# A change to a kernel

A Trainium2 kernel in Tile for eight cores. Each change is traced through the code before it is run; then its result is given, and at the end why.

## The inputs

From the reference program:

~~~python
kernel_name = 'mk_seq_preln_d1_jaxref_r8_b5619e'
_drawn_inputs = setup_float32
def setup_float32(seed: int=0):
    np.random.seed(seed)
    _w = jnp.asarray
    def _L0_attn_setup():
        import jax, jax.numpy as jnp
        import numpy as np
        NUM_HEADS = 16
        key = jax.random.key(0)
        ks = jax.random.split(key, 9)
        B, S, D = (2, 256, 256)
        scale = 1.0 / np.sqrt(D).astype(np.float32)
        x = jax.random.normal(ks[0], (B, S, D), jnp.float32)
        wq = jax.random.normal(ks[1], (D, D), jnp.float32) * scale
        wk = jax.random.normal(ks[2], (D, D), jnp.float32) * scale
        wv = jax.random.normal(ks[3], (D, D), jnp.float32) * scale
        wo = jax.random.normal(ks[4], (D, D), jnp.float32) * scale
        bq = jax.random.normal(ks[5], (D,), jnp.float32) * 0.02
        bk = jax.random.normal(ks[6], (D,), jnp.float32) * 0.02
        bv = jax.random.normal(ks[7], (D,), jnp.float32) * 0.02
        bo = jax.random.normal(ks[8], (D,), jnp.float32) * 0.02
        return {'x': x, 'wq': wq, 'bq': bq, 'wk': wk, 'bk': bk, 'wv': wv, 'bv': bv, 'wo': wo, 'bo': bo}
    _L0_attn_in = _L0_attn_setup()
    def _L0_ffn_setup():
        import jax, jax.numpy as jnp
        import numpy as np
        NUM_EXPERTS = 64
        TOP_K = 8
        HIDDEN = 256
        INTER = 128
        key = jax.random.key(0)
        k1, k2, k3, k4 = jax.random.split(key, 4)
        scale = 1.0 / np.sqrt(HIDDEN)
        hidden_states = jax.random.normal(k1, (4, 256, HIDDEN), dtype=jnp.float32)
        gate_w = jax.random.normal(k2, (NUM_EXPERTS, HIDDEN), dtype=jnp.float32) * scale
        w13 = jax.random.normal(k3, (NUM_EXPERTS, 2 * INTER, HIDDEN), dtype=jnp.float32) * scale
        w2 = jax.random.normal(k4, (NUM_EXPERTS, HIDDEN, INTER), dtype=jnp.float32) * (1.0 / np.sqrt(INTER))
        return {'hidden_states': hidden_states, 'gate_w': gate_w, 'w13': w13, 'w2': w2}
    _L0_ffn_in = _L0_ffn_setup()
    _d = {'L0_attn_x': _L0_attn_in['x'], 'L0_attn_wq': _L0_attn_in['wq'], 'L0_attn_bq': _L0_attn_in['bq'], 'L0_attn_wk': _L0_attn_in['wk'], 'L0_attn_bk': _L0_attn_in['bk'], 'L0_attn_wv': _L0_attn_in['wv'], 'L0_attn_bv': _L0_attn_in['bv'], 'L0_attn_wo': _L0_attn_in['wo'], 'L0_attn_bo': _L0_attn_in['bo'], 'L0_ffn_gate_w': _L0_ffn_in['gate_w'], 'L0_ffn_w13': _L0_ffn_in['w13'], 'L0_ffn_w2': _L0_ffn_in['w2']}
    _x0 = _d['L0_attn_x']
    _d['L0_attn_x'] = jax.random.normal(jax.random.fold_in(jax.random.key(0), 1), (8, 256, 256), dtype=_x0.dtype)
    del _x0
    return _d
def setup_float32(seed=0):
    import zlib
    import numpy as np
    out = dict(_drawn_inputs(seed))
    spreads = {}
    factors = {'L0_attn_bq': 8.0, 'L0_attn_bk': 8.0, 'L0_attn_bv': 2.694, 'L0_attn_bo': 2.777}
    for name, (base, spread) in spreads.items():
        noise = np.random.default_rng([zlib.crc32(name.encode()), seed]).standard_normal(out[name].shape)
        drawn = base * np.exp(spread * noise) if base else spread * noise
        out[name] = jnp.asarray(drawn.astype(out[name].dtype))
    for name, factor in factors.items():
        out[name] = (out[name] * factor).astype(out[name].dtype)
    return out
def setup_inputs():
    return {k: jnp.asarray(v).astype(jnp.bfloat16) for k, v in setup_float32(0).items()}
~~~

## The kernel

This version passes the check below.

~~~python
import concourse.bass as bass
import concourse.tile as tile
from concourse import mybir
from concourse.masks import make_identity
from contextlib import ExitStack
ALL = ("core_a", "core_b", "hbm")
GROUPS = [list(range(8))]
BF = mybir.dt.bfloat16
F32 = mybir.dt.float32
I32 = mybir.dt.int32
AF = mybir.ActivationFunctionType
OP = mybir.AluOpType
AX = mybir.AxisListType
ENG = {mybir.EngineType.PE, mybir.EngineType.Activation, mybir.EngineType.DVE}
CAP = 32
OVT = 32
KOV = 3
def input_shard_spec():
    return {"L0_attn_x": (ALL, None, None)}
def kernel(tc: tile.TileContext, ins: dict, outs: list) -> None:
    nc = tc.nc
    out = outs[0]
    x_d = ins["L0_attn_x"]
    w13_d = ins["L0_ffn_w13"].ap()
    w2_d = ins["L0_ffn_w2"].ap()
    with ExitStack() as es:
        one = es.enter_context(tc.sbuf_pool(name="one", bufs=1))
        work = es.enter_context(tc.sbuf_pool(name="work", bufs=2))
        hp = es.enter_context(tc.sbuf_pool(name="hp", bufs=8))
        psum = es.enter_context(tc.psum_pool(name="psum", bufs=2))
        def pb_(name, dt=F32, tag="b", bufs=6):
            return psum.tile([128, 512 if dt == F32 else 1024], dt, name=name, tag=tag, bufs=bufs)
        def pl_(name, dt=F32):
            return pb_(name, dt, "l", 2)
        def T(shape, dt, name):
            return one.tile(shape, dt, name=name)
        def vcopy(o, i):
            nc.vector.tensor_copy(o, i)
        def acopy(o, i):
            nc.scalar.copy(out=o, in_=i)
        nc.scalar.preload_act_table_set("natural_log_exp_and_others")
        x_sb = T([128, 2, 256], BF, "x_sb")
        wqk = T([128, 2, 2, 256], BF, "wqk")
        wvo = T([128, 2, 2, 256], BF, "wvo")
        brow = T([1, 4, 256], BF, "brow")
        gw = T([64, 256], BF, "gw")
        w13 = T([128, 8, 2, 256], BF, "w13")
        w2 = T([128, 8, 2, 128], BF, "w2")
        wload = lambda n: ins["L0_attn_" + n].ap().rearrange("(t p) d -> p t d", p=128)
        nc.sync.dma_start(out=x_sb[:], in_=x_d[0].rearrange("(t p) d -> p t d", p=128))
        nc.scalar.dma_start(out=wqk[:, 0], in_=wload("wq"))
        pid = nc.sync.partition_id()
        nc.scalar.dma_start(out=wqk[:, 1], in_=wload("wk"))
        for i, n in enumerate(("bq", "bk")):
            nc.scalar.dma_start(out=brow[:, i], in_=ins["L0_attn_" + n][:].unsqueeze(0))
        nc.sync.dma_start(out=wvo[:, 0], in_=wload("wv"))
        for h in range(2):
            nc.sync.dma_start(out=w13[:, 4 * h:4 * h + 4],
                              in_=w13_d[bass.ds(pid * 8 + 4 * h, 4)].rearrange("e (g p) h -> p e g h", p=128))
        nc.sync.dma_start(out=wvo[:, 1], in_=wload("wo"))
        nc.sync.dma_start(out=w2[:], in_=w2_d[bass.ds(pid * 8, 8)].rearrange("e (p t) i -> p e t i", t=2))
        eps = T([128, 1], F32, "eps")
        nc.gpsimd.memset(eps[:], 1e-5)
        ident = T([128, 128], BF, "ident")
        make_identity(nc, ident[:])
        wqkT = T([128, 2, 2, 16, 32], BF, "wqkT")
        bpad = T([1, 2, 16, 32], BF, "bpad")
        ones = T([128, 128], BF, "ones")
        nc.gpsimd.memset(ones[:], 1.0)
        wz = T([128, 512], BF, "wz")
        nc.vector.memset(wz[:], 0.0)
        nc.vector.memset(wqkT[:], 0.0)
        nc.vector.memset(bpad[:], 0.0)
        cmask = T([128, 128], BF, "cmask")
        nc.gpsimd.affine_select(out=cmask[:], in_=ones[:], compare_op=OP.is_ge, fill=0.0, base=0,
                                pattern=[[1, 128]], channel_multiplier=-1)
        vaug = T([128, 2, 16, 17], BF, "vaug")
        for i, n in ((2, "bv"), (3, "bo")):
            nc.gpsimd.dma_start(out=brow[:, i], in_=ins["L0_attn_" + n][:].unsqueeze(0))
        nc.gpsimd.dma_start(out=gw[:], in_=ins["L0_ffn_gate_w"][:, :])
        nc.gpsimd.memset(vaug[:, :, :, 16:17], 1.0)
        iota1 = T([128, 32], BF, "iota1")
        nc.gpsimd.iota(iota1[:], pattern=[[1, 32]], base=1, channel_multiplier=0, allow_small_or_imprecise_dtypes=True)
        iota4 = T([128, 32, 4], BF, "iota4")
        nc.gpsimd.iota(iota4[:], pattern=[[1, 32], [0, 4]], base=1, channel_multiplier=0, allow_small_or_imprecise_dtypes=True)
        revp = T([1, 64], F32, "revp")
        nc.gpsimd.iota(revp[:], pattern=[[1, 64]], base=1, channel_multiplier=0, allow_small_or_imprecise_dtypes=True)
        xn = T([128, 2, 256], BF, "xn")
        xnT = T([128, 2, 256], BF, "xnT")
        wvoT = T([128, 2, 2, 256], BF, "wvoT")
        bcol = T([128, 8], F32, "bcol")
        qkT = T([128, 2, 4, 256], BF, "qkT")
        pT = T([128, 16, 384], BF, "pT")
        x1 = T([128, 2, 256], F32, "x1")
        xn2 = T([128, 2, 256], BF, "xn2")
        xn2T = T([128, 2, 256], BF, "xn2T")
        gwT = T([128, 2, 64], BF, "gwT")
        w13T = T([128, 2, 8, 256], BF, "w13T")
        w2T = T([128, 8, 256], BF, "w2T")
        attn = T([128, 2, 256], BF, "attn")
        attnT = T([128, 2, 256], BF, "attnT")
        def tps(ps, srcs, width=128):
            for i, s in enumerate(srcs):
                nc.tensor.transpose(ps[: s.shape[1], width * i:width * i + s.shape[0]], s,
                                    ident[: s.shape[0], : s.shape[0]])
        def quad(src):
            return [src[:, t, 128 * k:128 * k + 128] for k in range(2) for t in range(2)]
        def transpose_act(src, dst, engs):
            for t in range(2):
                ps = pb_("tp", BF)
                tps(ps, [src[:, t, 128 * k:128 * k + 128] for k in range(2)])
                engs[t](dst[:, :, 128 * t:128 * t + 128], ps[:, 0:256].rearrange("p (k c) -> p k c", k=2))
        def heat(n):
            if n:
                heater = pb_("heater")
            for i in range(n):
                nc.tensor.matmul(heater[:], lhsT=wz[:, 0:128], rhs=wz[:], start=True, stop=True)
        def ln_bn(st, x, t):
            nc.vector.bn_stats(out=st[:, t], in_=x[:, t, :])
        def ln_new():
            return work.tile([128, 2, 6], F32, name="st", tag="st")
        def ln_stats(st, nmr=None):
            mv = work.tile([128, 2, 2], F32, name="mv", tag="mv")
            rs = work.tile([128, 2], F32, name="rs", tag="rs")
            for t in range(2):
                nc.vector.bn_aggr(out=mv[:, t], in_=st[:, t])
            if nmr is not None:
                nc.gpsimd.tensor_scalar(nmr[:], mv[:, 1, 0:1], -1.0, None, op0=OP.mult)
            nc.scalar.activation(rs[:], mv[:, :, 1], AF.Ln, bias=eps[:])
            nc.scalar.activation(rs[:], rs[:], AF.Exp, scale=-0.5)
            return mv, rs
        def ln_apply(x, o, mv, rs):
            for t in range(2):
                nc.vector.tensor_scalar(o[:, t, :], x[:, t, :], mv[:, t, 0:1], rs[:, t:t + 1], op0=OP.subtract, op1=OP.mult)
        def bias_cols():
            pb = pb_("pb")
            for i in range(8):
                nc.tensor.matmul(pb[:, i:i + 1],
                                 lhsT=bpad[:, i // 4, 4 * (i % 4):4 * (i % 4) + 4, :].rearrange("p h d -> p (h d)"),
                                 rhs=ones[0:1, 0:1], start=True, stop=True)
            vcopy(bcol[:], pb[:, 0:8])
        def proj(g):
            pq = [pl_("pq"), pl_("pk")]
            for w in range(2):
                for k in range(2):
                    nc.tensor.matmul(pq[w][:, 0:256],
                                     lhsT=wqkT[:, w, k, 4 * g:4 * g + 4, :].rearrange("p h d -> p (h d)"),
                                     rhs=xnT[:, k], start=(k == 0), stop=(k == 1))
            nc.vector.tensor_scalar(qkT[:, 0, g], pq[0][:, 0:256], bcol[:, g:g + 1], None, op0=OP.add)
            if g == 0:
                nc.scalar.activation(qkT[:, 1, g], pq[1][:, 0:256], AF.Identity, bias=bcol[:, 4 + g:5 + g])
            else:
                nc.vector.tensor_scalar(qkT[:, 1, g], pq[1][:, 0:256], bcol[:, 4 + g:5 + g], None, op0=OP.add)
        def wvo_prep(w, eng):
            ps = pb_("tpv", BF)
            tps(ps, quad(wvo[:, w]))
            eng(wvoT[:, w].rearrange("p k c -> p (k c)"), ps[:, 0:512])
        def vproj(t):
            pv = pb_("pv")
            nc.tensor.matmul(pv[:, 0:256], lhsT=ones[0:1, :], rhs=brow[:, 2], start=True, stop=False)
            for k in range(2):
                nc.tensor.matmul(pv[:, 0:256], lhsT=xnT[:, k, 128 * t:128 * t + 128], rhs=wvoT[:, 0, k], start=False, stop=(k == 1))
            vcopy(vaug[:, t, :, 0:16], pv[:, 0:256].rearrange("p (h d) -> p h d", d=16))
        w13b = [(e, g, k) for e in range(8) for k in range(2) for g in range(2)]
        def wprep_t(i):
            ps = pb_("tpw", BF)
            if i < 4:
                tps(ps, [w13[:, e, g, 128 * k:128 * k + 128] for e, g, k in w13b[8 * i:8 * i + 8]])
            elif i < 6:
                tps(ps, [w2[:, e, t] for e in range(4 * i - 16, 4 * i - 12) for t in range(2)])
            else:
                tps(ps, [gw[:, 128 * k:128 * k + 128] for k in range(2)], width=64)
            return ps
        def wprep_e(i, ps, eng):
            if i < 4:
                eng(w13T[:, :, 2 * i:2 * i + 2, :].rearrange("p k e c -> p e k c"),
                    ps[:].rearrange("p (e k c) -> p e k c", e=2, k=2))
            elif i < 6:
                eng(w2T[:, 4 * i - 16:4 * i - 12, :].rearrange("p e c -> p (e c)"), ps[:])
            else:
                eng(gwT[:].rearrange("p k c -> p (k c)"), ps[:, 0:128])
        def wprep_h(i, ps, h, eng):
            if i < 4:
                eng(w13T[:, :, 2 * i + h, :], ps[:, 512 * h:512 * h + 512].rearrange("p (k c) -> p k c", k=2))
            else:
                e = 4 * i - 16 + 2 * h
                eng(w2T[:, e:e + 2, :].rearrange("p e c -> p (e c)"), ps[:, 512 * h:512 * h + 512])
        def wprep(i, eng):
            wprep_e(i, wprep_t(i), eng)
        def scores(g, js=range(4)):
            for j in js:
                ps = pb_("sc")
                b = 32 * j
                nc.tensor.matmul(ps[:, 0:256], lhsT=qkT[b:b + 32, 1, g, 0:128], rhs=qkT[b:b + 32, 0, g, :],
                                 start=True, stop=True, tile_position=(b, 0))
                nc.tensor.matmul(ps[:, 256:384], lhsT=qkT[b:b + 32, 1, g, 128:256], rhs=qkT[b:b + 32, 0, g, 128:256],
                                 start=True, stop=True, tile_position=(b, 0))
                nc.scalar.activation(pT[:, 4 * g + j, :], ps[:, 0:384], AF.Exp, scale=0.25)
        def masks(g, eng=nc.vector):
            for h0 in (4 * g, 4 * g + 2):
                diag = pT[:, h0:h0 + 2, :].rearrange("p h (b c) -> p h b c", c=128)[:, :, 0::2, :]
                eng.tensor_mul(diag, diag, cmask[:].unsqueeze(1).unsqueeze(1).to_broadcast([128, 2, 2, 128]))
        def pvm(g, po):
            for h in range(4 * g, 4 * g + 4):
                c = 17 * h
                nc.tensor.matmul(po[0][:, c:c + 17], lhsT=pT[:, h, 0:128], rhs=vaug[:, 0, h, :], start=True, stop=True)
            for h in range(4 * g, 4 * g + 4):
                c = 17 * h
                nc.tensor.matmul(po[1][:, c:c + 17], lhsT=pT[:, h, 128:256], rhs=vaug[:, 0, h, :], start=True, stop=False)
                nc.tensor.matmul(po[1][:, c:c + 17], lhsT=pT[:, h, 256:384], rhs=vaug[:, 1, h, :], start=False, stop=True)
        rec = T([128, 2, 16], F32, "rec")
        def residual(t):
            pps = pb_("pp%d" % t)
            nc.tensor.matmul(pps[:, 0:256], lhsT=ones[0:1, :], rhs=brow[:, 3], start=True, stop=False)
            nc.tensor.matmul(pps[:, 0:256], lhsT=ident[:], rhs=x_sb[:, t], start=False, stop=False)
            return pps
        def normalize(po, t):
            pr = po[t][:, 0:272].rearrange("p (h d) -> p h d", d=17)
            nc.vector.reciprocal(rec[:, t], pr[:, :, 16])
            nc.vector.tensor_mul(attn[:, t].rearrange("p (h d) -> p h d", d=16), pr[:, :, 0:16],
                                 rec[:, t].unsqueeze(2).to_broadcast([128, 16, 16]))
        def tp2(src, dst, t, eng):
            ps = pb_("tp", BF)
            tps(ps, [src[:, t, 128 * k:128 * k + 128] for k in range(2)])
            eng(dst[:, :, 128 * t:128 * t + 128], ps[:, 0:256].rearrange("p (k c) -> p k c", k=2))
        def oproj(pps, st, t):
            o = pps[:, 0:256]
            for k in range(2):
                nc.tensor.matmul(o, lhsT=attnT[:, k, 128 * t:128 * t + 128], rhs=wvoT[:, 1, k], start=False, stop=(k == 1))
            nc.vector.bn_stats(out=st[:, t], in_=o)
        S = T([128, 2, 2, 8, 32, 4], BF, "S")
        Sc = T([128, 2, 2, 8, 32, 4], BF, "Sc")
        ST = T([128, 2, 2, 8, 128], BF, "ST")
        PC = [(t, g) for t in range(2) for g in range(2)]
        snd = {p: T([128, 8, 2, 128], BF, "snd%d%d" % p) for p in PC}
        rcv = {p: T([128, 8, 2, 16, 2, 4], BF, "rcv%d%d" % p) for p in PC}
        ret = {p: T([128, 8, 256], BF, "ret%d%d" % p) for p in PC}
        rr = {p: T([128, 8, 256], BF, "rr%d%d" % p) for p in PC}
        y = T([128, 2, 256], BF, "y")
        every = [T([128, 8, 256], BF, "every%d" % t) for t in range(2)]
        A2A = "R P S F -> S P R F"
        AG = "R P F -> S P R F"
        def spread(src, t, g):
            return src[:, t].rearrange("p (r g j) -> p g r j", g=2, j=4)[:, g].unsqueeze(2).to_broadcast([128, 8, 32, 4])
        def slots(t, g, hs=(0, 8)):
            a, b = hs
            nc.vector.tensor_tensor(S[:, t, g, a:b], spread(posm, t, g)[:, a:b],
                                    iota4[:].unsqueeze(1).to_broadcast([128, b - a, 32, 4]), op=OP.is_equal)
        def gather_mm(t, g, engs):
            for h in range(2):
                for k in range(2):
                    ps = pb_("pgx")
                    nc.tensor.matmul(ps[:], lhsT=xn2[:, t, 128 * k:128 * k + 128],
                                     rhs=S[:, t, g, 4 * h:4 * h + 4].rearrange("p r c j -> p (r c j)"), start=True, stop=True)
                    engs[2 * h + k](snd[t, g][:, 4 * h:4 * h + 4, k], ps[:].rearrange("p (r s) -> p r s", r=4))
        good = T([128, 2, 2, 16], BF, "good")
        gcnt = T([1, 1], I32, "gcnt")
        def check_mark(t):
            nc.gpsimd.tensor_scalar(good[:, 0, t], rec[:, t], 1e-30, None, op0=OP.is_ge)
            nc.gpsimd.tensor_scalar(good[:, 1, t], rec[:, t], 1e20, None, op0=OP.is_le)
        def check_sums():
            pc = pl_("pc")
            nc.tensor.matmul(pc[0:1, 0:64], lhsT=ones[:, 0:1], rhs=good[:].rearrange("p a t h -> p (a t h)"), start=True, stop=True)
            with nc.allow_low_precision("integer counts"):
                nc.vector.tensor_reduce(gcnt[:], pc[0:1, 0:64], axis=AX.X, op=OP.add)
        call = T([128, 2, 64], BF, "call")
        msk = T([128, 2, 64], BF, "msk")
        posm = T([128, 2, 64], BF, "posm")
        m8 = T([128, 2, 8], F32, "m8")
        zp = T([128, 2, 64], F32, "zp")
        ex = T([128, 2, 64], F32, "ex")
        nm = T([128, 2], F32, "nm")
        sm = T([128, 2], F32, "sm")
        rc = T([128, 2], F32, "rc")
        te = lambda ap: ap.rearrange("p t e -> p (t e)")
        def ln2(st, mv, rs, t):
            nc.vector.bn_aggr(out=mv[:, t], in_=st[:, t])
            nc.scalar.activation(rs[:, t:t + 1], mv[:, t, 1:2], AF.Ln, bias=eps[:])
            nc.scalar.activation(rs[:, t:t + 1], rs[:, t:t + 1], AF.Exp, scale=-0.5)
        def logits(t):
            p = pl_("pl")
            for k in range(2):
                nc.tensor.matmul(p[:, 0:64], lhsT=xn2T[:, k, 128 * t:128 * t + 128], rhs=gwT[:, k], start=(k == 0), stop=(k == 1))
            return p
        def top_max(p, t):
            nc.vector.max(out=m8[:, t], in_=p[:, 0:64])
        def top_rest(p, t):
            nc.vector.match_replace(out=zp[:, t], in_to_replace=m8[:, t], in_values=p[:, 0:64], imm_value=-3.0e38)
        def top_mask(p, t):
            nc.vector.tensor_tensor(msk[:, t], zp[:, t], p[:, 0:64], op=OP.not_equal)
            pp = pb_("ppos")
            nc.tensor.matmul(pp[:, 0:64], lhsT=cmask[:], rhs=msk[:, t], start=True, stop=True)
            return pp
        def place(pp, t):
            nc.vector.tensor_mul(posm[:, t], pp[:, 0:64], msk[:, t])
        def softmax(p, t):
            nc.gpsimd.tensor_scalar(nm[:, t:t + 1], m8[:, t, 0:1], -1.0, None, op0=OP.mult)
            nc.scalar.activation(ex[:, t], p[:, 0:64], AF.Exp, bias=nm[:, t:t + 1], accum_out=sm[:, t:t + 1])
            nc.gpsimd.tensor_mul(ex[:, t], ex[:, t], msk[:, t])
        warm = T([1, 1], F32, "warm")
        def weights():
            nc.vector.reciprocal(rc[:], sm[:])
            nc.vector.tensor_mul(call[:], ex[:], rc[:].unsqueeze(2).to_broadcast([128, 2, 64]))
        def tail(po, first=False):
            st = ln_new()
            mv = work.tile([128, 2, 2], F32, name="mv", tag="mv")
            rs = work.tile([128, 2], F32, name="rs", tag="rs")
            pps = [residual(0)]
            for t in range(2):
                normalize(po, t)
                if first:
                    check_mark(t)
            if first:
                wprep(6, acopy)
            tp2(attn, attnT, 0, acopy)
            if first:
                p2 = wprep_t(2)
            tp2(attn, attnT, 1, acopy)
            oproj(pps[0], st, 0)
            pps.append(residual(1))
            ln2(st, mv, rs, 0)
            oproj(pps[1], st, 1)
            if first:
                check_sums()
                wprep_h(2, p2, 0, acopy)
            ln2(st, mv, rs, 1)
            for t in range(2):
                nc.vector.tensor_scalar(xn2[:, t, :], pps[t][:, 0:256], mv[:, t, 0:1], rs[:, t:t + 1], op0=OP.subtract, op1=OP.mult)
            if first:
                heat(2)
            tp2(xn2, xn2T, 0, vcopy)
            for t in range(2):
                acopy(x1[:, t], pps[t][:, 0:256])
            if first:
                wprep_h(2, p2, 1, acopy)
        with tc.manual_schedule(engines=ENG):
            heat(7)
            pw = []
            for w in range(2):
                ps = pb_("wtp", BF)
                tps(ps, quad(wqk[:, w]))
                pw.append(ps[:, 0:512].rearrange("p (a b) -> p a b", a=4))
            def wevac(w, k, eng):
                eng(wqkT[:, w, k, :, 0:16], pw[w][:, 2 * k:2 * k + 2].rearrange("p t (h d) -> p (t h) d", d=16))
            st = ln_new()
            for t in range(2):
                ln_bn(st, x_sb, t)
            mv, rs = ln_stats(st)
            ln_apply(x_sb, xn, mv, rs)
            wevac(0, 0, acopy)
            wevac(0, 1, acopy)
            vcopy(bpad[:, :, :, 0:16], brow[:, 0:2].rearrange("p w (h d) -> p w h d", d=16))
            wevac(1, 0, vcopy)
            transpose_act(xn, xnT, [acopy, vcopy])
            wevac(1, 1, acopy)
            bias_cols()
            proj(0)
            wvo_prep(0, vcopy)
            heat(1)
            scores(0, (0, 1))
            proj(1)
            scores(0, (2, 3))
            vproj(0)
            scores(1, (0, 1))
            proj(2)
            scores(1, (2, 3))
            vproj(1)
            scores(2, (0, 1))
            proj(3)
            masks(0, nc.gpsimd)
            scores(2, (2, 3))
            masks(1, nc.gpsimd)
            wprep(0, vcopy)
            scores(3, (0, 1))
            po = [pl_("po0"), pl_("po1")]
            pvm(0, po)
            scores(3, (2, 3))
            masks(2)
            pvm(1, po)
            wvo_prep(1, acopy)
            pvm(2, po)
            masks(3)
            wprep(1, acopy)
            pvm(3, po)
            tail(po, True)
        ngood = nc.values_load(gcnt[0:1, 0:1], min_val=0, max_val=8192)
        with tc.If(ngood < 8192):
            mx = T([128, 2, 4], F32, "mx")
            mpad = T([128, 2, 128], BF, "mpad")
            nc.vector.memset(mpad[:], 0.0)
            pos = T([128, 2, 272], F32, "pos")
            with tc.For_i(0, 4, 1) as g:
                qg, kg = qkT[:, 0, bass.ds(g, 1)], qkT[:, 1, bass.ds(g, 1)]
                qs, ks = T([128, 256], BF, "qs"), T([128, 256], BF, "ks")
                vcopy(qs[:].unsqueeze(1), qg)
                vcopy(ks[:].unsqueeze(1), kg)
                for j in range(4):
                    b = 32 * j
                    for t in range(2):
                        nk = 128 * (t + 1)
                        ps = pb_("fsc")
                        sc = work.tile([128, 256], F32, name="fs", tag="fs")
                        nc.tensor.matmul(ps[:, 0:nk], lhsT=qs[b:b + 32, 128 * t:128 * t + 128], rhs=ks[b:b + 32, 0:nk],
                                         start=True, stop=True, tile_position=(b, 0))
                        vcopy(sc[:, 0:nk], ps[:, 0:nk])
                        nc.gpsimd.affine_select(out=sc[:, nk - 128:nk], in_=sc[:, nk - 128:nk], compare_op=OP.is_ge, fill=-3.0e38,
                                                base=0, pattern=[[-1, 128]], channel_multiplier=1)
                        nc.vector.tensor_reduce(mx[:, t, j:j + 1], sc[:, 0:nk], axis=AX.X, op=OP.max)
                nc.vector.tensor_scalar(mpad[:, :, 16::32], mx[:], -1.0, None, op0=OP.mult)
                ps = pb_("mtp", BF)
                tps(ps, [mpad[:, t] for t in range(2)])
                nc.vector.tensor_add(qs[:], qs[:], ps[:, 0:256])
                for j in range(4):
                    nc.gpsimd.affine_select(out=ks[32 * j:32 * j + 32], in_=ks[32 * j:32 * j + 32],
                                            compare_op=OP.not_equal, fill=1.0, base=-16, pattern=[[0, 256]], channel_multiplier=1)
                pe = T([128, 4, 384], BF, "pe")
                vg = T([128, 2, 4, 17], BF, "vg")
                vcopy(vg[:], vaug[:, :, bass.ds(g * 4, 4), :])
                pg = [pl_("pg0"), pl_("pg1")]
                for j in range(4):
                    ps = pb_("fe")
                    b, c = 32 * j, 17 * j
                    nc.tensor.matmul(ps[:, 0:256], lhsT=ks[b:b + 32, 0:128], rhs=qs[b:b + 32, :], start=True, stop=True,
                                     tile_position=(b, 0))
                    nc.tensor.matmul(ps[:, 256:384], lhsT=ks[b:b + 32, 128:256], rhs=qs[b:b + 32, 128:256],
                                     start=True, stop=True, tile_position=(b, 0))
                    nc.scalar.activation(pe[:, j], ps[:, 0:384], AF.Exp, scale=0.25)
                    for d in (0, 256):
                        nc.gpsimd.affine_select(out=pe[:, j, d:d + 128], in_=pe[:, j, d:d + 128], compare_op=OP.is_ge, fill=0.0,
                                                base=0, pattern=[[1, 128]], channel_multiplier=-1)
                    nc.tensor.matmul(pg[0][:, c:c + 17], lhsT=pe[:, j, 0:128], rhs=vg[:, 0, j], start=True, stop=True)
                    nc.tensor.matmul(pg[1][:, c:c + 17], lhsT=pe[:, j, 128:256], rhs=vg[:, 0, j], start=True, stop=False)
                    nc.tensor.matmul(pg[1][:, c:c + 17], lhsT=pe[:, j, 256:384], rhs=vg[:, 1, j], start=False, stop=True)
                for t in range(2):
                    vcopy(pos[:, t, bass.ds(g * 68, 68)], pg[t][:, 0:68])
            tail([pos[:, 0], pos[:, 1]])
        Sd = T([128, 8, 32, 4], BF, "Sd")
        om = T([128, 2, 64], BF, "om")
        cov = T([128, 2, 64], BF, "cov")
        ot = T([128, 2], BF, "ot")
        rkm = T([128, 2], BF, "rkm")
        So = T([128, 2, OVT], BF, "So")
        SoT = T([OVT, 2, 128], BF, "SoT")
        icnt = T([1, 1], I32, "icnt")
        ind = T([1, 64], F32, "ind")
        key = T([1, 64], F32, "key")
        top = T([1, 8], F32, "top")
        eid = T([1, KOV], I32, "eid")
        pick = T([1, KOV, 64], BF, "pick")
        xo = T([128, 2, OVT], BF, "xo")
        co = T([64, OVT], BF, "co")
        sel = T([64, KOV, 128], BF, "sel")
        w13o = [T([128, 2, 256], BF, "w13o%d" % k) for k in range(KOV)]
        w2o = [T([128, 2, 128], BF, "w2o%d" % k) for k in range(KOV)]
        woT = [T([128, 6, 128], BF, "woT%d" % k) for k in range(KOV)]
        oh = T([128, KOV, OVT], BF, "oh")
        orow = T([OVT, 256], BF, "orow")
        ENG2 = ENG | {mybir.EngineType.Pool}
        with tc.collective(replica_groups=GROUPS, sems=10,
                           shared_outs=[rcv[p][:] for p in PC] + [rr[p][:] for p in PC] + [e[:] for e in every]) as cc:
            def send(i, dst, src, whole=None, **kw):
                inc = cc.remote_dma_broadcast_einops(dst, src, remote_sem=cc.sems[i], **kw)
                cc.wait_inc(cc.sems[i], inc, acquire=[whole if whole is not None else dst])
            def slots_c(t, g, eng=nc.vector):
                eng.tensor_tensor(Sc[:, t, g], S[:, t, g], spread(call, t, g), op=OP.mult)
            def slots_p(t, g, a):
                sub = Sd[:, a:a + 4]
                nc.gpsimd.tensor_tensor(sub, spread(posm, t, g)[:, a:a + 4],
                                        iota4[:].unsqueeze(1).to_broadcast([128, 4, 32, 4]), op=OP.subtract)
                nc.gpsimd.tensor_scalar(S[:, t, g, a:a + 4], sub, 0.0, None, op0=OP.is_equal)
            def gather_send(t, g):
                send(2 * t + g, rcv[t, g][:].rearrange("p r k a b j -> p r (k a b j)"),
                     snd[t, g][:].rearrange("p r a b -> p r (a b)"), rearrange=A2A)
            def gather(t, g, engs):
                gather_mm(t, g, engs)
                gather_send(t, g)
            def over_mark():
                nc.vector.tensor_scalar(om[:], posm[:], float(CAP), None, op0=OP.is_gt)
                nc.vector.tensor_reduce(ot[:], om[:], axis=AX.X, op=OP.max)
                nc.vector.tensor_mul(cov[:], call[:], om[:])
            def over_rank():
                prk, pcs = pl_("prk"), pl_("pcs")
                nc.tensor.matmul(prk[:, 0:2], lhsT=cmask[:], rhs=ot[:], start=True, stop=False, skip_group_check=True)
                nc.tensor.matmul(prk[:, 1:2], lhsT=ones[:], rhs=ot[:, 0:1], start=False, stop=True, skip_group_check=True)
                nc.tensor.matmul(pcs[0:1, 0:128], lhsT=ones[:, 0:1], rhs=te(om[:]), start=True, stop=True)
                for t in range(2):
                    nc.tensor.matmul(pcs[0:1, 128:129], lhsT=ones[:, 0:1], rhs=ot[:, t:t + 1], start=(t == 0), stop=(t == 1))
                nc.vector.tensor_reduce(ind[:], pcs[0:1, 0:128].rearrange("p (t e) -> p e t", t=2), axis=AX.X, op=OP.add)
                nc.vector.tensor_mul(rkm[:], prk[:, 0:2], ot[:])
                nc.vector.scalar_tensor_tensor(key[:], ind[:], 0.0, revp[:], op0=OP.is_gt, op1=OP.mult)
                nc.vector.tensor_tensor(So[:], rkm[:].unsqueeze(2).to_broadcast([128, 2, OVT]),
                                        iota1[:, 0:OVT].unsqueeze(1).to_broadcast([128, 2, OVT]), op=OP.is_equal)
                nc.vector.max(out=top[:], in_=key[:])
                nc.vector.tensor_scalar(eid[:], top[:, 0:KOV], -1.0, 0.0, op0=OP.add, op1=OP.max)
                nc.vector.tensor_tensor(pick[:], key[:].unsqueeze(1).to_broadcast([1, KOV, 64]),
                                        top[:, 0:KOV].unsqueeze(2).to_broadcast([1, KOV, 64]), op=OP.is_equal)
                with nc.allow_low_precision("integer counts"):
                    nc.vector.scalar_tensor_tensor(icnt[:], pcs[0:1, 128:129], float(OVT), top[:, KOV:KOV + 1],
                                                   op0=OP.is_gt, op1=OP.add)
            def over_load():
                _, evs = nc.values_load_multi_w_load_instructions(eid[:], engines=[mybir.EngineType.SP], min_val=0, max_val=63)
                for k, ev in enumerate(evs):
                    nc.sync.dma_start(out=w13o[k][:], in_=w13_d[bass.ds(ev, 1)].rearrange("e (g p) h -> p (e g) h", p=128))
                    nc.sync.dma_start(out=w2o[k][:], in_=w2_d[bass.ds(ev, 1)].rearrange("e (p t) i -> p (e t) i", t=2))
            def over_gather():
                pov, psl = pl_("pov"), pl_("psl")
                for k in range(2):
                    for t in range(2):
                        nc.tensor.matmul(pov[:, OVT * k:OVT * k + OVT], lhsT=xn2[:, t, 128 * k:128 * k + 128], rhs=So[:, t],
                                         start=(t == 0), stop=(t == 1))
                for t in range(2):
                    nc.tensor.matmul(pov[0:64, 2 * OVT:3 * OVT], lhsT=cov[:, t], rhs=So[:, t], start=(t == 0), stop=(t == 1))
                for k in range(KOV):
                    nc.tensor.matmul(psl[0:64, 128 * k:128 * k + 128], lhsT=pick[0:1, k], rhs=ones[0:1, :], start=True, stop=True)
                acopy(xo[:].rearrange("p k c -> p (k c)"), pov[:, 0:2 * OVT])
                acopy(co[:], pov[0:64, 2 * OVT:3 * OVT])
                vcopy(sel[:].rearrange("p k c -> p (k c)"), psl[0:64, 0:128 * KOV])
            def over_misc():
                pst = pb_("pso", BF)
                for t in range(2):
                    nc.tensor.transpose(pst[0:OVT, 128 * t:128 * t + 128], So[:, t], ident[:])
                vcopy(SoT[:].rearrange("p t c -> p (t c)"), pst[0:OVT, 0:256])
            def over_w(k, eng):
                ps = pb_("otp", BF)
                tps(ps, [w13o[k][:, g, 128 * i:128 * i + 128] for g in range(2) for i in range(2)] + [w2o[k][:, t] for t in range(2)])
                eng(woT[k][:].rearrange("p a c -> p (a c)"), ps[:, 0:768])
            def over_up():
                pgo, puo, pcb = pl_("pgo"), pb_("puo"), pl_("pcb")
                for k in range(KOV):
                    for o, dst in ((0, pgo), (1, puo)):
                        for i in range(2):
                            nc.tensor.matmul(dst[:, OVT * k:OVT * k + OVT], lhsT=woT[k][:, 2 * o + i], rhs=xo[:, i],
                                             start=(i == 0), stop=(i == 1))
                    nc.tensor.matmul(pcb[:, OVT * k:OVT * k + OVT], lhsT=sel[:, k], rhs=co[:], start=True, stop=True)
                n = KOV * OVT
                sg = hp.tile([128, n], BF, name="sgo", tag="sgo", bufs=1)
                nc.scalar.activation(sg[:], pgo[:, 0:n], AF.Silu)
                ohf = oh[:].rearrange("p k c -> p (k c)")
                nc.vector.tensor_mul(ohf, sg[:], puo[:, 0:n])
                nc.vector.tensor_mul(ohf, ohf, pcb[:, 0:n])
            def over_down():
                poo = pl_("poo")
                for k in range(KOV):
                    nc.tensor.matmul(poo[0:OVT, 0:256], lhsT=oh[:, k], rhs=woT[k][:, 4:6].rearrange("p a c -> p (a c)"),
                                     start=(k == 0), stop=(k == KOV - 1))
                acopy(orow[:], poo[0:OVT, 0:256])
            hts = {}
            def up(t, g, js=range(4)):
                for j in js:
                    e = 4 * g + j
                    gu = pb_("gu")
                    for o in range(2):
                        for k in range(2):
                            nc.tensor.matmul(gu[:, 256 * o:256 * o + 256], lhsT=w13T[:, k, e, 128 * o:128 * o + 128],
                                             rhs=rcv[t, g][:, :, k, :, :, j].rearrange("p r a b -> p b r a"),
                                             start=(k == 0), stop=(k == 1))
                    sg = hp.tile([128, 256], BF, name="sg", tag="sg", bufs=3)
                    nc.scalar.activation(sg[:], gu[:, 0:256], AF.Silu)
                    hT = hp.tile([128, 2, 128], BF, name="hT", tag="hT")
                    nc.vector.tensor_mul(hT[:].rearrange("p b s -> p (b s)"), sg[:], gu[:, 256:512])
                    hts[t, g, j] = hT
            def down(t, g):
                for q in range(4):
                    ps = pb_("po")
                    for i in range(2):
                        b, j = q // 2, 2 * (q % 2) + i
                        nc.tensor.matmul(ps[:, 256 * i:256 * i + 256], lhsT=hts[t, g, j][:, b], rhs=w2T[:, 4 * g + j],
                                         start=True, stop=True)
                    (vcopy if q == 1 else acopy)(ret[t, g][:, 2 * q:2 * q + 2].rearrange("p a d -> p (a d)"), ps[:])
                send(4 + 2 * t + g, rr[t, g][:].rearrange_multi_partition("(c a) r d -> c a r d", a=8),
                     ret[t, g][:].rearrange_multi_partition("(s c) a d -> s c a d", s=8), whole=rr[t, g][:],
                     rearrange="R S c a d -> S c a R d")
            def stt(t, g, eng):
                ps = pb_("pst", BF)
                for r in range(8):
                    nc.tensor.transpose(ps[:, 128 * r:128 * r + 128], Sc[:, t, g, r].rearrange("p c j -> p (c j)"), ident[:])
                eng(ST[:, t, g].rearrange("p r c -> p (r c)"), ps[:])
            accs = {}
            def combine(t, g):
                if g == 0:
                    accs[t] = pl_("acc%d" % t)
                for r in range(8):
                    nc.tensor.matmul(accs[t][:, 0:256], lhsT=ST[:, t, g, r], rhs=rr[t, g][:, r],
                                     start=(g == 0 and r == 0), stop=(t == 1 and g == 1 and r == 7))
            def combine_over(t):
                nc.tensor.matmul(accs[t][:, 0:256], lhsT=SoT[:, t], rhs=orow[:], start=False, stop=(t == 0))
            def result(t):
                nc.vector.tensor_add(y[:, t].rearrange("p (c i) -> p c i", i=2),
                                     accs[t][:, 0:256].rearrange("p (i c) -> p c i", i=2),
                                     x1[:, t].rearrange("p (c i) -> p c i", i=2))
                send(8 + t, every[t][:], y[:, t], repeat=AG)
                ov = out.rearrange("r (t p) f -> p r t f", p=128)
                for q in range(2):
                    nc.sync.dma_start(out=ov[:, 4 * q:4 * q + 4, t], in_=every[t][:, 4 * q:4 * q + 4])
            with tc.manual_schedule(engines=ENG2):
                tp2(xn2, xn2T, 1, vcopy)
                p0 = logits(0)
                p1 = logits(1)
                p4 = wprep_t(4)
                top_max(p0, 0)
                wprep_h(4, p4, 0, vcopy)
                top_rest(p0, 0)
                top_max(p1, 1)
                heat(1)
                q0 = top_mask(p0, 0)
                top_rest(p1, 1)
                heat(1)
                q1 = top_mask(p1, 1)
                place(q0, 0)
                softmax(p0, 0)
                softmax(p1, 1)
                nc.scalar.activation(warm[:], sm[0:1, 0:1], AF.Silu)
                slots(0, 0, (0, 4))
                slots(0, 0, (4, 8))
                heat(1)
                gather_mm(0, 0, [vcopy, acopy, vcopy, acopy])
                gather_send(0, 0)
                slots(0, 1)
                p3 = wprep_t(3)
                wprep_h(4, p4, 1, acopy)
                place(q1, 1)
                slots_p(1, 1, 0)
                gather_mm(0, 1, [acopy, acopy, vcopy, acopy])
                gather_send(0, 1)
                slots_p(1, 1, 4)
                slots(1, 0)
                wprep_e(3, p3, vcopy)
                gather(1, 0, [acopy, vcopy, acopy, acopy])
                weights()
                up(0, 0, (0, 1))
                p5 = wprep_t(5)
                gather(1, 1, [acopy, vcopy, acopy, acopy])
                up(0, 0, (2, 3))
                wprep_e(5, p5, vcopy)
                over_mark()
                over_rank()
                over_load()
                up(0, 1, (0,))
                down(0, 0)
                slots_c(0, 0)
                up(0, 1, (1, 2, 3))
                over_gather()
                over_misc()
                up(1, 0, (0,))
                down(0, 1)
                slots_c(0, 1)
                slots_c(1, 0, nc.gpsimd)
                slots_c(1, 1, nc.gpsimd)
                stt(0, 0, vcopy)
                up(1, 0, (1, 2, 3))
                over_w(0, vcopy)
                over_w(1, acopy)
                down(1, 0)
                over_w(2, vcopy)
                stt(0, 1, vcopy)
                up(1, 1)
                over_up()
                stt(1, 0, vcopy)
                down(1, 1)
                over_down()
            nres = nc.values_load(icnt[0:1, 0:1], min_val=0, max_val=256)
            with tc.If(nres > 0):
                nc.vector.memset(SoT[:], 0.0)
                rkey = T([1, 64], F32, "rkey")
                nex = T([1, 1], F32, "nex")
                nexi = T([1, 1], I32, "nexi")
                rtop = T([1, 8], F32, "rtop")
                ei = T([1, 1], I32, "ei")
                vcopy(rkey[:], key[:])
                nc.vector.tensor_scalar(ind[:], key[:], 0.0, None, op0=OP.is_gt)
                nc.vector.tensor_reduce(nex[:], ind[:], axis=AX.X, op=OP.add)
                vcopy(nexi[:], nex[:])
                nx = nc.values_load(nexi[0:1, 0:1], min_val=0, max_val=64)
                w13e = T([128, 2, 256], BF, "w13e")
                w2e = T([128, 2, 128], BF, "w2e")
                wT = T([128, 6, 128], BF, "wT")
                ce = T([128, 2, 1], F32, "ce")
                with tc.For_i(0, nx, 1):
                    nc.vector.max(out=rtop[:], in_=rkey[:])
                    nc.vector.tensor_scalar(ei[:], rtop[:, 0:1], -1.0, None, op0=OP.add)
                    nc.vector.tensor_scalar(ind[:], rkey[:], rtop[:, 0:1], None, op0=OP.not_equal)
                    nc.vector.tensor_mul(rkey[:], rkey[:], ind[:])
                    ev = nc.values_load(ei[0:1, 0:1], min_val=0, max_val=63)
                    nc.sync.dma_start(out=w13e[:], in_=w13_d[bass.ds(ev, 1)].rearrange("e (g p) h -> p (e g) h", p=128))
                    nc.sync.dma_start(out=w2e[:], in_=w2_d[bass.ds(ev, 1)].rearrange("e (t p) i -> p (e t) i", p=128))
                    vcopy(ce[:], cov[:, :, bass.ds(ev, 1)])
                    ps = pb_("ftp", BF)
                    tps(ps, [w13e[:, g, 128 * k:128 * k + 128] for g in range(2) for k in range(2)] + [w2e[:, t] for t in range(2)])
                    vcopy(wT[:].rearrange("p a c -> p (a c)"), ps[:, 0:768])
                    gu = pb_("fgu")
                    for o in range(2):
                        for k in range(2):
                            nc.tensor.matmul(gu[:, 256 * o:256 * o + 256], lhsT=wT[:, 2 * o + k], rhs=xn2T[:, k],
                                             start=(k == 0), stop=(k == 1))
                    sg = hp.tile([128, 256], BF, name="fsg", tag="sg", bufs=3)
                    nc.scalar.activation(sg[:], gu[:, 0:256], AF.Silu)
                    h = hp.tile([128, 256], BF, name="fh", tag="hT")
                    nc.vector.tensor_mul(h[:], sg[:], gu[:, 256:512])
                    po = pb_("fpo")
                    for t in range(2):
                        nc.tensor.matmul(po[:, 256 * t:256 * t + 256], lhsT=h[:, 128 * t:128 * t + 128],
                                         rhs=wT[:, 4:6].rearrange("p a c -> p (a c)"), start=True, stop=True)
                        nc.vector.scalar_tensor_tensor(x1[:, t], po[:, 256 * t:256 * t + 256], ce[:, t], x1[:, t],
                                                       op0=OP.mult, op1=OP.add)
            with tc.manual_schedule(engines=ENG):
                combine(0, 0)
                stt(1, 1, acopy)
                combine(0, 1)
                combine_over(0)
                result(0)
                combine(1, 0)
                combine_over(1)
                combine(1, 1)
                result(1)
~~~

## The check

Each version is built for the chip and then run in the instruction-level simulator with its race detector on. The run must end, and the outputs must be finite and agree with the reference within bounds. A version can fail by a data race, a semaphore race, a deadlock, NaN or inf, wrong values, a read of memory that it has not written, or a refusal by the build. The simulator fills memory that was never written with NaN and refuses most reads of bytes that still belong to an earlier tile. Tile gives a tile its slot at its first write; tiles of one tag take their slots in the order in which the code first writes them, while other ready work may be reordered; a deadlock over slots is found when the kernel is built.

## Change 1, to the kernel above

~~~diff
--- before.py
+++ after.py
@@ -179,12 +179,15 @@
                 eng(w2T[:, 4 * i - 16:4 * i - 12, :].rearrange("p e c -> p (e c)"), ps[:])
             else:
                 eng(gwT[:].rearrange("p k c -> p (k c)"), ps[:, 0:128])
-        def wprep_h(i, ps, h, eng):
+        def half(i, h, eng):
+            ps = pb_("tph", BF)
             if i < 4:
-                eng(w13T[:, :, 2 * i + h, :], ps[:, 512 * h:512 * h + 512].rearrange("p (k c) -> p k c", k=2))
+                tps(ps, [w13[:, e, g, 128 * k:128 * k + 128] for e, g, k in w13b[8 * i + 4 * h:8 * i + 4 * h + 4]])
+                eng(w13T[:, :, 2 * i + h, :], ps[:, 0:512].rearrange("p (k c) -> p k c", k=2))
             else:
                 e = 4 * i - 16 + 2 * h
-                eng(w2T[:, e:e + 2, :].rearrange("p e c -> p (e c)"), ps[:, 512 * h:512 * h + 512])
+                tps(ps, [w2[:, a, t] for a in (e, e + 1) for t in range(2)])
+                eng(w2T[:, e:e + 2, :].rearrange("p e c -> p (e c)"), ps[:, 0:512])
         def wprep(i, eng):
             wprep_e(i, wprep_t(i), eng)
         def scores(g, js=range(4)):
@@ -246,9 +249,11 @@
             a, b = hs
             nc.vector.tensor_tensor(S[:, t, g, a:b], spread(posm, t, g)[:, a:b],
                                     iota4[:].unsqueeze(1).to_broadcast([128, b - a, 32, 4]), op=OP.is_equal)
-        def gather_mm(t, g, engs):
+        def gather_mm(t, g, engs, mid=lambda: None):
             for h in range(2):
                 for k in range(2):
+                    if h == 1 and k == 1:
+                        mid()
                     ps = pb_("pgx")
                     nc.tensor.matmul(ps[:], lhsT=xn2[:, t, 128 * k:128 * k + 128],
                                      rhs=S[:, t, g, 4 * h:4 * h + 4].rearrange("p r c j -> p (r c j)"), start=True, stop=True)
@@ -288,6 +293,7 @@
             nc.vector.match_replace(out=zp[:, t], in_to_replace=m8[:, t], in_values=p[:, 0:64], imm_value=-3.0e38)
         def top_mask(p, t):
             nc.vector.tensor_tensor(msk[:, t], zp[:, t], p[:, 0:64], op=OP.not_equal)
+        def rank_mm(t):
             pp = pb_("ppos")
             nc.tensor.matmul(pp[:, 0:64], lhsT=cmask[:], rhs=msk[:, t], start=True, stop=True)
             return pp
@@ -296,6 +302,7 @@
         def softmax(p, t):
             nc.gpsimd.tensor_scalar(nm[:, t:t + 1], m8[:, t, 0:1], -1.0, None, op0=OP.mult)
             nc.scalar.activation(ex[:, t], p[:, 0:64], AF.Exp, bias=nm[:, t:t + 1], accum_out=sm[:, t:t + 1])
+        def softmask(t):
             nc.gpsimd.tensor_mul(ex[:, t], ex[:, t], msk[:, t])
         warm = T([1, 1], F32, "warm")
         def weights():
@@ -314,25 +321,22 @@
                 wprep(6, acopy)
             tp2(attn, attnT, 0, acopy)
             if first:
-                p2 = wprep_t(2)
+                half(2, 0, vcopy)
             tp2(attn, attnT, 1, acopy)
             oproj(pps[0], st, 0)
             pps.append(residual(1))
+            acopy(x1[:, 0], pps[0][:, 0:256])
             ln2(st, mv, rs, 0)
             oproj(pps[1], st, 1)
             if first:
                 check_sums()
-                wprep_h(2, p2, 0, acopy)
+            acopy(x1[:, 1], pps[1][:, 0:256])
             ln2(st, mv, rs, 1)
             for t in range(2):
                 nc.vector.tensor_scalar(xn2[:, t, :], pps[t][:, 0:256], mv[:, t, 0:1], rs[:, t:t + 1], op0=OP.subtract, op1=OP.mult)
             if first:
-                heat(2)
-            tp2(xn2, xn2T, 0, vcopy)
-            for t in range(2):
-                acopy(x1[:, t], pps[t][:, 0:256])
-            if first:
-                wprep_h(2, p2, 1, acopy)
+                heat(3)
+            tp2(xn2, xn2T, 0, acopy)
         with tc.manual_schedule(engines=ENG):
             heat(7)
             pw = []
@@ -593,45 +597,47 @@
                 for q in range(2):
                     nc.sync.dma_start(out=ov[:, 4 * q:4 * q + 4, t], in_=every[t][:, 4 * q:4 * q + 4])
             with tc.manual_schedule(engines=ENG2):
-                tp2(xn2, xn2T, 1, vcopy)
                 p0 = logits(0)
+                tp2(xn2, xn2T, 1, acopy)
+                top_max(p0, 0)
+                top_rest(p0, 0)
+                half(2, 1, acopy)
+                top_mask(p0, 0)
+                q0 = rank_mm(0)
                 p1 = logits(1)
-                p4 = wprep_t(4)
-                top_max(p0, 0)
-                wprep_h(4, p4, 0, vcopy)
-                top_rest(p0, 0)
+                heat(1)
                 top_max(p1, 1)
-                heat(1)
-                q0 = top_mask(p0, 0)
+                place(q0, 0)
                 top_rest(p1, 1)
-                heat(1)
-                q1 = top_mask(p1, 1)
-                place(q0, 0)
                 softmax(p0, 0)
                 softmax(p1, 1)
                 nc.scalar.activation(warm[:], sm[0:1, 0:1], AF.Silu)
                 slots(0, 0, (0, 4))
                 slots(0, 0, (4, 8))
-                heat(1)
-                gather_mm(0, 0, [vcopy, acopy, vcopy, acopy])
+                top_mask(p1, 1)
+                heat(2)
+                gather_mm(0, 0, [vcopy, acopy, acopy, vcopy], lambda: slots(0, 1))
                 gather_send(0, 0)
-                slots(0, 1)
-                p3 = wprep_t(3)
-                wprep_h(4, p4, 1, acopy)
+                q1 = rank_mm(1)
+                half(3, 0, acopy)
                 place(q1, 1)
+                slots(1, 0)
+                softmask(0)
+                softmask(1)
                 slots_p(1, 1, 0)
-                gather_mm(0, 1, [acopy, acopy, vcopy, acopy])
+                gather_mm(0, 1, [acopy, vcopy, acopy, acopy])
+                half(3, 1, vcopy)
+                half(4, 0, vcopy)
                 gather_send(0, 1)
                 slots_p(1, 1, 4)
-                slots(1, 0)
-                wprep_e(3, p3, vcopy)
-                gather(1, 0, [acopy, vcopy, acopy, acopy])
+                gather(1, 0, [acopy, vcopy, acopy, vcopy])
+                half(4, 1, acopy)
                 weights()
                 up(0, 0, (0, 1))
-                p5 = wprep_t(5)
+                half(5, 0, vcopy)
                 gather(1, 1, [acopy, vcopy, acopy, acopy])
                 up(0, 0, (2, 3))
-                wprep_e(5, p5, vcopy)
+                half(5, 1, vcopy)
                 over_mark()
                 over_rank()
                 over_load()
~~~

### Trace

1. The hunks, in order.
 - `wprep_h` becomes `half(i, h, eng)`, with its own PSUM tile `pb_("tph", BF)` (tag "b", six slots) and four transposes.
 - `gather_mm` gains `mid`, called before the pgx tile with h=1, k=1.
 - `top_mask` loses its matmul to `rank_mm(t)` (tile ppos, tag "b").
 - `softmax` loses the Pool multiply to `softmask(t)`.
 - `tail`: `half(2, 0, vcopy)` replaces `wprep_t(2)` and its first `wprep_h`. The x1 copies move up after each `oproj`. `heat(2)` becomes `heat(3)`. xn2T's first half is evacuated on ScalarE, and the second half of weight group 2 leaves `tail`.
 - The opening of the collective block is reordered. Groups 3, 4 and 5 become half pieces.

2. Are the `half` indices right for w13? `w13b` lists e, then k, then g, so each expert owns four entries. For i=2, h=0 the slice is 16:20, which is expert 4: (k0,g0), (k0,g1), (k1,g0), (k1,g1). `tps` puts them at columns 0, 128, 256 and 384. The destination `w13T[:, :, 2 * i + h, :]` is [128, 2, 256], and the source `ps[:, 0:512]` viewed "p (k c)" has c = g*128 + col. For i=3, h=1 the slice is 28:32, expert 7, the last of 32 entries. These are the former values.

3. For w2: i=4, h=0 gives e=0, i=4, h=1 gives e=2, i=5, h=0 gives e=4 and i=5, h=1 gives e=6. The sources are (e,0), (e,1), (e+1,0), (e+1,1), which is 512 columns, and `w2T[:, e:e + 2, :]` is 2*256. The order agrees. The tile is 1024 bf16, one 2 KiB bank. Each transpose is 128 wide at a 256-byte offset, so its pairs are aligned words.

4. Is every expert's weight written before its first read? `wprep(0)` and `wprep(1)` cover w13T experts 0 to 3. Halves (2,0), (2,1), (3,0) and (3,1) cover 4, 5, 6 and 7. `up(0, 0, ...)` reads 0 to 3; the first reader of expert 4 is `up(0, 1, (0,))`, after all four. w2T 0 to 3 come from halves (4,0) and (4,1), before `down(0, 0)`. Experts 4 to 7 come from (5,0) and (5,1), before `down(0, 1)`. `wprep(6)` for gwT stays in `tail(po, True)`, before `logits(0)`. No use of `wprep_h`, p2, p3, p4 or p5 remains.

5. Do the earlier x1 copies read a finished sum? `acopy(x1[:, 0], pps[0][:, 0:256])` follows `oproj(pps[0], st, 0)`, whose last matmul has `stop=(k == 1)`; nothing writes pps[0] afterwards. `residual(1)` between them starts a group in its own tile, hence another bank. The second copy follows `oproj(pps[1], st, 1)`. The value is the same as at the old place. VectorE's `bn_stats` and the ScalarE copy both read pps[0]; the Trainium skill's PSUM page says two engines on one bank and quadrant collide even for reads. Tile serializes same-bank accesses of two engines within a tensor, so the new neighbour is ordered. In the fallback, `tail` without `first` rewrites x1 as before.

6. PSUM slots in `tail`: the "b" tiles are pp0, tpw, tp, tph, tp, pp1, heater, tp. The seventh first write (heater) needs one freed: tpw is freed by its `acopy`, issued long before. The tph evacuation is a VectorE copy after both `normalize` calls, whose inputs po0 and po1 come from earlier TensorE work. pp0 and pp1 are held until the xn2 `tensor_scalar`, whose inputs include no later tile. "l": pc takes a slot of po0 or po1 after `normalize` has read them.

7. Slots in the collective block. "b" first writes run: tp, tph(2,1), ppos0, heater, heater, pgx0 to pgx3, ppos1, tph(3,0), four pgx, tph(3,1), tph(4,0), four pgx, tph(4,1), gu, gu, tph(5,0), and so on. Could TensorE wait for a slot whose reader waits for later TensorE work? pgx1, the seventh, needs one freed: tp's is freed by the ScalarE copy in `tp2(xn2, xn2T, 1, acopy)`. For pgx2 there is tph's, again freed by a ScalarE copy already queued. ppos0 is read by `place(q0, 0)`, queued on VectorE behind `top_max(p1, 1)`. That needs `logits(1)`, which stands before the first heater and uses tag "l". No loop. The old p3, p4 and p5 tiles that stayed open over several steps are gone, so fewer slots are held.

8. ppos1: `rank_mm(1)` comes after `gather_mm(0, 0, ...)`. Its msk[:, 1] is written by `top_mask(p1, 1)` on VectorE before that gather's copies. Its reader `place(q1, 1)` needs nothing later. The halves' evacuations directly follow their transposes.

9. "l": p0 and p1 fill both slots. p0's last read is the softmax activation. p1's last is `top_mask(p1, 1)` or that activation, before `over_rank` takes prk and pcs.

10. Does `mid` come too late? `slots(0, 1)` writes S[:, 0, 1] from posm[:, 0], which `place(q0, 0)` has written. Its reader is `gather_mm(0, 1, ...)`, later. VectorE order is copy pgx0, slots, copy pgx3; pgx1 and pgx2 go to ScalarE. The region differs from S[:, 0, 0] being read by TensorE. `engs[2 * h + k]` still indexes four functions.

11. Cross-engine chains. Pool's compute: nm(0), nm(1), softmask(0), softmask(1), then `slots_p(1, 1, 0)`. nm(1) needs m8[:, 1] from `top_max(p1, 1)`. softmask(1) needs ex from ScalarE and msk[:, 1], both earlier. `slots_p` needs posm[:, 1] from `place(q1, 1)`, earlier. `weights()` reads ex after both softmasks, sm from the activations. `slots(1, 0)` follows `place(q1, 1)` and precedes `gather(1, 0)`. `slots_p(1, 1, 4)` precedes `gather(1, 1)`. All Pool operands are in SBUF, as GpSimd requires.

12. Does `logits(0)` before `tp2(xn2, xn2T, 1, ...)` read unwritten data? It reads xn2T columns 0:128, written in `tail`; `logits(1)` reads 128:256 after the second `tp2`. cmask ranks each t alone, so separating the two rank matmuls alters no number.

13. Sends: `gather_send(0, 1)` now follows two halves, but snd[0, 1] is fully copied before them. The sends keep their sequence 0, 1, 2, 3 and their `cc.sems[i]`, identically on all eight cores. How the collective issues its waits is not printed; program order gives each send only earlier prerequisites.

14. The ScalarE table order holds: both Exp activations precede the `warm` Silu, as before. SBUF grows by nothing.

15. Forecast: no fault is found. The riskiest new access is the early ScalarE read of pps[0] beside `bn_stats`, closed by `oproj` ending its group first and by Tile's same-bank ordering. Next is the slot chain around ppos0, closed by `logits(1)` preceding the heater. A pass is expected.

Verdict before the run: it passes the check (chance of passing: 88 in 100).

### Result

The version passed the check.

## Why change 1 passed

A near version read memory that it had not written, or went out of bounds:

~~~text
concourse.bass_interp.WorkerFailure: Worker process crashed during simulation: 1 (exit code 1), 2 (exit code 1), 3 (exit code 1), 4 (exit code 1), 5 (exit code 1), 6 (exit code 1), 7 (exit code 1), 8 (exit code 1)
Worker 1 raised RuntimeError: Attempt to read data for sbuf tensor msk_194 (id: 64) accessed memory that's uninitialized
(The other workers' errors are in this exception's `raised`, and on stderr.)
~~~

From that version to this one:

~~~diff
--- before.py
+++ after.py
@@ -303,4 +303,5 @@
             nc.gpsimd.tensor_scalar(nm[:, t:t + 1], m8[:, t, 0:1], -1.0, None, op0=OP.mult)
             nc.scalar.activation(ex[:, t], p[:, 0:64], AF.Exp, bias=nm[:, t:t + 1], accum_out=sm[:, t:t + 1])
+        def softmask(t):
             nc.gpsimd.tensor_mul(ex[:, t], ex[:, t], msk[:, t])
         warm = T([1, 1], F32, "warm")
@@ -622,4 +623,6 @@
                 place(q1, 1)
                 slots(1, 0)
+                softmask(0)
+                softmask(1)
                 slots_p(1, 1, 0)
                 gather_mm(0, 1, [acopy, vcopy, acopy, acopy])
~~~

The change moves `top_mask(p1, 1)` below `softmax(p1, 1)`, past both `slots(0, 0, ...)` calls. That call is the first writer of `msk[:, 1]`, and the softmax multiply `nc.gpsimd.tensor_mul(ex[:, t], ex[:, t], msk[:, t])` reads it. This is the place that could most easily have broken.

In the near version the multiply was still the last line of `softmax`, so the trace of the code met the read of `msk[:, 1]` before any write of it. Tile records dependencies in the order in which the code issues accesses, so no edge could make that read follow the later write. Hence "sbuf tensor msk_194 ... accessed memory that's uninitialized"; all eight workers crashed, and worker 1's printed error names `msk`. The message gives no instruction, but the code leaves one reader, the multiply of `softmax(p1, 1)`: `msk[:, 0]` is written by `top_mask(p0, 0)` beforehand, and the other readers of `msk[:, 1]`, `rank_mm(1)` and `place(q1, 1)`, stand after `top_mask(p1, 1)`. The repair moves nothing but this multiply, and the version passes.

Here `def softmask(t):` takes the multiply out, and `softmask(0)` and `softmask(1)` stand after `place(q1, 1)`, well below `top_mask(p1, 1)`. The new position still precedes `weights()`, which reads `ex`. The kernel before the change was protected by issuing `q1 = top_mask(p1, 1)` ahead of both softmax calls. The deciding rule, first write before first read in code order, comes from the code and the message.

On a chip. No chip run of this version is shown, and a pass in the simulator leaves that open.

The trace in hindsight. The forecast was right. Step 11 decided it: softmask(1) needs `msk[:, 1]` and finds its writer `top_mask(p1, 1)` earlier, which is the order that the near version lacked. The closing step ranks the early ScalarE read of `pps[0]` and the `ppos0` slots above this read, though the near run shows that `msk` was the live risk. The pass settles the slot chain of step 7, which is judged when the kernel is built, and, for the simulator, the moved `gather_send(0, 1)` of step 13, which rested partly on collective code that is not printed.

To carry over. When a producer such as `top_mask` is moved later in a Tile schedule, list every helper that reads its buffer, including a read at the end of a helper named for something else, and check that the first write still comes before each one in code order.
